# A change to a kernel

A Trainium2 kernel in raw Bass. Each change is traced through the code before it is run; then its result is given, and at the end why.

## The inputs

The reference program's inputs, by name, type and shape:

~~~text
L0_attn_x: float32 [4, 512, 128]
L0_attn_norm_w: float32 [128]
L0_attn_norm_b: float32 [128]
L0_attn_in_proj_w: float32 [772, 128]
L0_attn_conv_w: float32 [512, 4]
L0_attn_conv_b: float32 [512]
L0_attn_dt_bias: float32 [4]
L0_attn_A_log: float32 [4]
L0_attn_D: float32 [4]
L0_attn_rms_w: float32 [256]
L0_attn_out_proj_w: float32 [128, 256]
L0_ffn_gate_w: float32 [8, 128]
L0_ffn_w1: float32 [8, 128, 128]
L0_ffn_b1: float32 [8, 128]
L0_ffn_w2: float32 [8, 128, 128]
L0_ffn_b2: float32 [8, 128]
L0_ffn_w3: float32 [8, 128, 128]
L0_ffn_b3: float32 [8, 128]
L0_ffn_sw1: float32 [256, 128]
L0_ffn_sw2: float32 [256, 128]
L0_ffn_sw3: float32 [128, 256]
L0_c: float32 [4, 128]
L0_wmod: float32 [128, 768]
L1_attn_W_q: float32 [128, 128]
L1_attn_W_k: float32 [128, 128]
L1_attn_W_v: float32 [128, 128]
L1_attn_W_o: float32 [128, 128]
L1_ffn_Wr: float32 [128, 8]
L1_ffn_W1: float32 [8, 128, 512]
L1_ffn_W2: float32 [8, 512, 128]
L1_c: float32 [4, 128]
L1_wmod: float32 [128, 768]
~~~

## The kernel

This version passes the check below. Parts that the changes do not touch are left out, as marked.

~~~python
from contextlib import ExitStack
import concourse.bass as bass
from concourse import mybir
F32 = mybir.dt.float32
BF16 = mybir.dt.bfloat16
ALU = mybir.AluOpType
ACT = mybir.ActivationFunctionType
AX_X = mybir.AxisListType.X
P = 128
B, S, D = 4, 512, 128
TPB = S // P
NT = B * TPB
NTOK = B * S
# ... lines 14 to 18 left out
NH, DK = 16, 8
QG = NH // 4
# ... lines 21 to 27 left out
NEG = -1e30
# ... lines 29 to 43 left out
def offsets(fields):
    out, at = {}, 0
# ... lines 46 to 49 left out
def adaln_kernel(nc, x_in, mixw_in, moe0_in, attn_in, moe1_in, const_in, b3_in, bconst_in, kones_in, out, stop=9):
    with ExitStack() as ctx:
# ... lines 52 to 54 left out
        def sem(name):
            if name not in sems:
                sems[name] = ctx.enter_context(nc.semaphore(name))
            return sems[name]
        ps = ctx.enter_context(nc.psum_tensor("ps", [P, 8, 512], F32))
# ... lines 60 to 72 left out
        ident, identb = w["ident"], w["identb"]
        x = sb("x", [P, NT, D])
        xn = sb("xn", [P, NT, D])
        hT = sb("hT", [P, NTOK])
        siluc = sb("siluc", [P, 8])
        modT = sb("modT", [P, 6, 2, B])
        mod0 = sb("mod0", [P, B, 3 * D])
# ... lines 80 to 149 left out
        ar.at = later
        qaug = ar.take(2 * 8 * S, BF16).rearrange("p (k a t) -> p k a t", k=2, a=8)
        kaug = ar.take(2 * NH * S, BF16).rearrange("p (k a t) -> p k a t", k=2, a=NH)
        va = ar.take(2 * TPB * NH * 32).rearrange("p (k t h d) -> p k t h d", k=2, t=TPB, h=NH)
        used = Area(packed["moe0"], offsets(PACKS["moe0"])[1])
        ropet = used.take(4 * S).rearrange("p (k t) -> p k t", k=4)
        qk = used.take(2 * S).rearrange("p (k t) -> p k t", k=2)
        junk = used.take(2 * S, BF16).rearrange("p (k t) -> p k t", k=2)
        pc = ar.take(6 * S, BF16).rearrange("p (a i t) -> p a i t", a=2, i=3)
        pt = ar.take(3 * 2 * S).rearrange("p (k a t) -> p k a t", k=3, a=2)
        mx = ar.take(2 * 16).rearrange("p (k q j) -> p k q j", k=2, q=4)
        mres = ar.take(16).rearrange("p (q j) -> p q j", q=4)
        mpc = ar.take(2 * 48, BF16).rearrange("p (k q j i) -> p k q j i", k=2, q=4, j=4)
        mT = ar.take(2 * S, BF16).rearrange("p (k t) -> p k t", k=2)
        used = Area(packed["mixw"], offsets(PACKS["mixw"])[1])
        ot = used.take(S)
        rden = ar.take(16).rearrange("p (q j) -> p q j", q=4)
        at = ar.take(TPB * D).rearrange("p (q h d) -> p q h d", q=TPB, h=NH)
        aT = used.take(S)
        ao = used.take(S)
        ar.at = later
# ... lines 171 to 183 left out
        posu = sb("posu", [P, NT], mybir.dt.uint32)
        slots_x = nc.dram_tensor("slots_x", (NBLK * P, D), F32, kind="Internal").ap()
        slots_y = nc.dram_tensor("slots_y", (NBLK * P, D), F32, kind="Internal").ap()
        qkd = nc.dram_tensor("qk_parts", (B, 2, P, 3, S), BF16, kind="Internal").ap()
# ... lines 188 to 195 stand in the diff
            sp.dma_start(packed["mixw"][:, :], mixw_in).then_inc(sem("ld_mixw"), 16)
            sp.dma_start(packed["const"][:, :], const_in).then_inc(sem("ld_const"), 16)
            sp.dma_start(bconst[:, :], bconst_in).then_inc(sem("ld_bconst"), 16)
            sp.dma_start(packed["moe0"][:, :], moe0_in).then_inc(sem("ld_moe0"), 16)
            sp.dma_start(packed["attn"][:, :], attn_in).then_inc(sem("ld_attn"), 16)
            sp.wait_ge(sem("pool_const"), 3)
            sp.dma_start(slots_x.rearrange("(j p) d -> p j d", p=P), zeros[:, :].unsqueeze(1)
                         .to_broadcast([P, NBLK, D])).then_inc(sem("slots_clear"), 16)
            if stop >= 2:
                sp.wait_ge(sem("x1"), NT)
                sp.dma_start(b3f[:, :], b3_in.rearrange("p e d -> p (e d)")).then_inc(sem("ld_b3"), 16)
                sp.dma_start(packed["moe1"][:, :], moe1_in).then_inc(sem("ld_moe1"), 16)
            if stop >= 3:
# ... lines 209 to 230 stand in the diff
                    if g == 0 and b >= 2:
                        sp.wait_ge(sem("pv"), 32 * (b - 1))
# ... lines 233 to 240 stand in the diff
                sp.wait_ge(sem("stored"), 16)
                return
            sp.wait_ge(sem("scattered"), 16 * NT)
            slots = slots_x.rearrange("(j p) d -> p j d", p=P)
            for c, js in enumerate(BLOCK_GROUPS):
                sp.dma_start(xb[:, js, :], slots[:, js, :]).then_inc(sem(f"ld_blocks{c}"), 16)
            slots = slots_y.rearrange("(j p) d -> p j d", p=P)
            for c, js in enumerate(BLOCK_GROUPS):
                sp.wait_ge(sem("pr"), DENSE + js.stop)
                sp.dma_start(slots[:, js, :], ys[:, js, :]).then_inc(sem("ys_out"), 16)
            for b in range(B):
                sp.wait_ge(sem("x4"), b + 1)
                ts = slice(TPB * b, TPB * (b + 1))
                sp.dma_start(out[:, ts, :], x[:, ts, :]).then_inc(sem("stored"), 16)
            sp.wait_ge(sem("stored"), 16 * B)
        def ln_stats(v, k, src, b):
            for t in range(TPB * b, TPB * (b + 1)):
                v.bn_stats(st[:, k, t, :], src[:, t, :]).then_inc(sem("ln_stats"), 1)
# ... lines 259 to 262 left out
        def ln_rstd(pool, k, b):
# ... lines 264 to 267 left out
            pool.tensor_scalar(rs[:, k, ts], mv[:, k, ts, 1], EPS, None, ALU.add).then_inc(sem("ln_var"), 1)
            pool.wait_ge(sem("ln_var"), B * k + b + 1)
            pool.tensor_tensor(rs[:, k, ts], rs[:, k, ts], neghalf[:, ts], ALU.pow).then_inc(sem("ln_rstd"), 1)
        def ln_apply(v, k, src, dst, b):
            v.wait_ge(sem("ln_rstd"), B * k + b + 1)
            for t in range(TPB * b, TPB * (b + 1)):
                v.tensor_scalar(dst[:, t, :], src[:, t, :], mv[:, k, t, 0:1], rs[:, k, t:t + 1],
                                ALU.subtract, ALU.mult).then_inc(sem("ln_out"), 1)
        @block.gpsimd
        def _(pool):
# ... lines 278 to 288 left out
            for i in range(NT + 3):
# ... lines 290 to 298 left out
                    pool.tensor_tensor(Dx[:, k], x3, w["D"].unsqueeze(2).to_broadcast([P, HEADS, HP]),
                                       ALU.mult).then_inc(sem("Dx"), 1)
# ... lines 301 to 306 left out
                if 0 <= i - 2 < NT:
                    t = i - 2
                    pool.wait_ge(sem("ssq"), t + 1)
                    pool.tensor_scalar(rr[:, t:t + 1], ssq[:, t:t + 1], 1.0 / DI, EPS, ALU.mult,
                                       ALU.add).then_inc(sem("msq"), 1)
# ... lines 312 to 314 left out
                if 0 <= i - 3:
                    t = i - 3
                    pool.wait_ge(sem("o_gated"), t + 1)
                    pool.tensor_tensor(x[:, t, :], x[:, t, :], o[:, t % 2, :], ALU.add).then_inc(sem("x1"), 1)
# ... lines 319 to 327 left out
            def step(ins):
                m[0] += 1
                ins.then_inc(sem("b3_step"), 1)
                pool.wait_ge(sem("b3_step"), m[0])
            step(pool.memset(b3p[:, :, :], 0.0))
            step(pool.tensor_copy(b3c[:, 0], b3f[:, :]))
            step(pool.tensor_tensor(b3r[:, :], b3f[:, :], b3c[:, 0], ALU.subtract))
            step(pool.tensor_copy(b3c[:, 1], b3r[:, :]))
            step(pool.tensor_tensor(b3c[:, 2], b3r[:, :], b3c[:, 1], ALU.subtract))
            for i in range(3):
                rows = slice(32 * (i + 1), 32 * (i + 2))
                step(pool.tensor_copy(b3p[rows].rearrange("p e d -> p (e d)"), b3c[rows, i]))
            for i in range(32):
                n, e = divmod(i, E0)
# ... lines 342 to 345 left out
                else:
                    pool.wait_ge(sem("yacc"), i)
                    pool.tensor_tensor(yacc[:, ts], yacc[:, ts], pr[:, i % 2, :], ALU.add).then_inc(sem("yacc"), 1)
# ... lines 349 to 353 left out
            pool.memset(kaug[:, :, :, :], 0.0).then_inc(sem("kaug_clear"), 1)
            pool.memset(va[:, :, :, :, :], 0.0).then_inc(sem("va_clear"), 1)
            pool.wait_ge(sem("va_clear"), 1)
            pool.memset(va[:, :, :, :, DK:DK + 1], 1.0).then_inc(sem("va_clear"), 1)
# ... lines 358 to 372 stand in the diff
            if stop > 3:
                for b in range(B):
                    ln_rstd(pool, 4, b)
                pool.wait_ge(sem("posu"), 1)
# ... lines 377 to 387 left out
        def _(act):
            act.wait_ge(sem("ld_mixw"), 16)
            act.activation(siluc[:, :], w["cT"], ACT.Silu).then_inc(sem("siluc"), 1)
            for b in range(B):
                act.wait_ge(sem("ln_rstd"), b + 1)
                for t in range(TPB * b, TPB * (b + 1)):
                    act.activation(h[:, t, :], x[:, t, :], ACT.Identity, bias=nmean[:, t:t + 1])\
                        .then_inc(sem("h_centered"), 1)
                for t in range(TPB * b, TPB * (b + 1)):
                    act.wait_ge(sem("h_centered"), t + 1)
                    act.activation(h[:, t, :], h[:, t, :], ACT.Identity, scale=rs[:, 0, t:t + 1])\
                        .then_inc(sem("h_normed"), 1)
            for b in range(B):
                act.wait_ge(sem("mod0_ps"), b + 1)
                act.activation(mod0[:, b, :], ps[:, 1 + b, 0:384], ACT.Identity).then_inc(sem("mod0"), 1)
            for b in range(B):
                act.wait_ge(sem("mod1_ps"), b + 1)
                act.activation(mod1[:, b, :], ps[:, MOD1_BANK[b], :], ACT.Identity).then_inc(sem("mod0"), 1)
            for b in range(B):
                act.wait_ge(sem("xnT_ps"), b + 1)
                act.activation(hT[:, b * S:(b + 1) * S], ps[:, 6 + b % 2, :], ACT.Identity,
                               scale=w["norm_w"], bias=w["norm_b"]).then_inc(sem("hT"), 1)
            def to_tokens(b):
                for c in range(3):
                    m = 3 * b + c
                    act.wait_ge(sem("xs_ps"), m + 1)
                    src = ps[:, 6 + m % 2, :].rearrange("p (t d) -> p t d", t=TPB)
                    ts = slice(TPB * b, TPB * (b + 1))
                    dst = xs[:, ts, c * P:(c + 1) * P] if c < 2 else Bt[:, ts, :]
                    act.activation(dst, src, ACT.Identity).then_inc(sem("xs_tok"), 1)
# ... lines 418 to 450 left out
            for i in range(NT + 2):
# ... lines 452 to 460 left out
                if 0 <= i - 2:
# ... lines 462 to 465 left out
                    act.activation(yT[:, k].rearrange("p a s -> p (a s)"), ps[:, 6, k * 256:(k + 1) * 256],
                                   ACT.Identity).then_inc(sem("yT"), 1)
                    if t >= 1:
                        act.wait_ge(sem("ssq"), t)
                    act.activation(ysq[:, :], y[:, k, :], ACT.Square, accum_out=ssq[:, t:t + 1])\
# ... lines 471 to 473 left out
            def hT_evac(k, layer, scale, bias):
                for b in range(B):
                    act.wait_ge(sem("xnT_ps"), B * (k - 1) + b + 1)
                    act.activation(hT[:, b * S:(b + 1) * S], ps[:, 6 + b % 2, :], ACT.Identity,
                                   scale=modT[:, scale, layer, b:b + 1], bias=modT[:, bias, layer, b:b + 1])\
                        .then_inc(sem("hT"), 1)
# ... lines 480 to 482 left out
            for i in range(32):
                n, e = divmod(i, E0)
# ... lines 485 to 492 left out
                act.activation(s3[:, i % 2, :], ps[:, 4 + i % 2, :], ACT.Identity).then_inc(sem("s3"), 1)
# ... lines 494 to 496 left out
                    act.wait_ge(sem("sg"), j - 1)
                else:
                    act.wait_ge(sem("p2_ps"), 31 + j)
                act.activation(gT[:, j % 2, :], ps[:, 2 + j % 2, :], ACT.Silu).then_inc(sem("sh"), 1)
# ... lines 501 to 515 stand in the diff
                k = u % 2
                act.wait_ge(sem("st_ps"), u + 1)
                if u >= 3:
# ... lines 519 to 532 stand in the diff
                act.wait_ge(sem("xnT_ps"), B * 3 + b + 1)
                act.activation(hT[:, b * S:(b + 1) * S], ps[:, 6 + b % 2, :], ACT.Identity).then_inc(sem("hT"), 1)
            act.wait_ge(sem("top_diff"), 1)
            act.activation(rt[:, 10, :, 0], rt[:, 9, :, 0], ACT.Exp).then_inc(sem("top_exp"), 1)
# ... lines 537 to 542 left out
        def _(v):
# ... lines 544 to 551 left out
            def step(ins):
                n[0] += 1
                ins.then_inc(sem("mod_step"), 1)
                v.wait_ge(sem("mod_step"), n[0])
            step(v.tensor_copy(modT[:, :, :, :].rearrange("p c l b -> p (c l b)"), ps[:, 0, 0:48]))
            g = modT[:, 2:6:3].rearrange("p i l b -> p i (l b)")
            step(v.tensor_scalar(guard_tmp[:, 0], g, 0.0, -0.5, ALU.is_ge, ALU.add))
            step(v.scalar_tensor_tensor(out=guard_tmp[:, 1], in0=g, scalar=-1.0, in1=g, op0=ALU.mult, op1=ALU.max))
            step(v.scalar_tensor_tensor(out=g, in0=guard_tmp[:, 1], scalar=0.25, in1=guard_tmp[:, 0], op0=ALU.max,
                                        op1=ALU.mult))
            v.tensor_scalar(g, g, 2.0, None, ALU.mult).then_inc(sem("modT"), 1)
            v.tensor_scalar(modT[:, 1:5:3], modT[:, 1:5:3], 1.0, None, ALU.add).then_inc(sem("modT"), 1)
            for i in range(B + 3):
                if i < B:
                    b, ts = i, slice(TPB * i, TPB * (i + 1))
                    v.wait_ge(sem("h_normed"), TPB * (b + 1))
                    v.wait_ge(sem("mod0"), b + 1)
                    v.tensor_tensor(h[:, ts, :], h[:, ts, :], mod0[:, b, D:2 * D].unsqueeze(1)
                                    .to_broadcast([P, TPB, D]), ALU.mult).then_inc(sem("h_scaled"), 1)
                if 0 <= i - 1 < B:
                    b, ts = i - 1, slice(TPB * (i - 1), TPB * i)
                    v.wait_ge(sem("h_scaled"), b + 1)
                    v.tensor_tensor(h[:, ts, :], h[:, ts, :], mod0[:, b, 0:D].unsqueeze(1)
                                    .to_broadcast([P, TPB, D]), ALU.add).then_inc(sem("h"), 1)
# ... lines 576 to 583 left out
            def softplus():
# ... lines 585 to 610 left out
                for m, ins in enumerate(chain):
                    v.wait_ge(sem("dt_step"), m + 1)
                    ins().then_inc(sem("dt_step"), 1)
# ... lines 614 to 644 left out
            for i in range(NT + 3):
# ... lines 646 to 670 left out
                if 0 <= i - 1 < NT and 0 < (i - 1) % TPB < TPB - 1:
# ... lines 672 to 676 left out
                    v.tensor_tensor(prev[:, k], prev[:, k], stp, ALU.add).then_inc(sem("prev"), 1)
# ... lines 678 to 681 left out
                if 0 <= t < NT:
# ... lines 683 to 689 left out
                    v.tensor_tensor(y3, yd, Dx[:, k], ALU.add).then_inc(sem("y_a"), 1)
                    if c > 0:
                        v.tensor_tensor(Yo[:, :, :], yo, bc(eact[:, 0, t, :]), ALU.mult).then_inc(sem("y_b"), 1)
                if u >= 0:
# ... lines 694 to 697 left out
                    v.scalar_tensor_tensor(out=o[:, l, :], in0=ps[:, 7, P * (1 + l):P * (2 + l)],
                                           scalar=rr[:, u:u + 1], in1=h[:, u, :], op0=ALU.mult,
                                           op1=ALU.add).then_inc(sem("o_sum"), 1)
                if 0 <= t < NT:
                    v.wait_ge(sem("y_a"), t + 1)
                    if c > 0:
                        v.wait_ge(sem("y_b"), 2 * (3 * b + c - 1) + 1)
                        v.tensor_tensor(y3, y3, Yo[:, :, :], ALU.add).then_inc(sem("y_b"), 1)
# ... lines 706 to 725 left out
            def rstep(ins):
                nr[0] += 1
                ins.then_inc(sem("route"), 1)
# ... lines 729 to 741 left out
            v.tensor_tensor(q[0], logits, bc8(one[2]), ALU.subtract).then_inc(sem("gate_shifted"), 1)
# ... lines 743 to 771 left out
            def product(i):
# ... lines 773 to 777 left out
                v.scalar_tensor_tensor(out=pr[:, i % 2, :], in0=ps[:, 6 + i % 2, :], scalar=w["b2"][:, e:e + 1],
                                       in1=s3[:, i % 2, :], op0=ALU.add, op1=ALU.mult).then_inc(sem("pr"), 1)
# ... lines 780 to 793 left out
            for n in range(B):
# ... lines 795 to 797 left out
                v.tensor_tensor(yacc[:, ts], yacc[:, ts], ps[:, Z_BANK[n], :], ALU.add).then_inc(sem("y0_sum"), 1)
# ... lines 799 to 801 left out
            for n in range(B):
                tt = slice(TPB * n, TPB * (n + 1))
                v.wait_ge(sem("y0T_ps"), n + 1)
                v.tensor_tensor(x[:, tt, :], x[:, tt, :], ps[:, 4 + n % 2, :].rearrange("p (t d) -> p t d", t=TPB),
                                ALU.add).then_inc(sem("x2"), 1)
            if stop == 2:
                return
            for b in range(B):
                v.wait_ge(sem("x2"), b + 1)
                ln_stats(v, 3, x, b)
# ... lines 812 to 912 stand in the diff
                return
            for b in range(B):
                v.wait_ge(sem("x3"), b + 1)
                ln_stats(v, 4, x, b)
                ln_moments(v, 4, b)
            for b in range(B):
                ln_apply(v, 4, x, xn, b)
                ts = slice(TPB * b, TPB * (b + 1))
                for i, op in ((2, ALU.mult), (1, ALU.add)):
# ... lines 922 to 935 left out
            rstep(v.tensor_tensor_scan(flat[1], w["segment"], flat[0], 0.0, ALU.mult, ALU.add))
            rstep(v.tensor_tensor(d[2], d[1][:, :, NT - 1:NT].to_broadcast([P, E1, NT]),
                                  w["full"].unsqueeze(1).to_broadcast([P, E1, NT]), ALU.is_gt))
            rstep(v.tensor_reduce(nblk[:, 0, :].unsqueeze(2), d[2], AX_X, ALU.add))
            rstep(v.tensor_tensor_scan(nblk[:, 1, :], ones[:, 0:E1], nblk[:, 0, :], 0.0, ALU.mult, ALU.add))
            rstep(v.tensor_tensor(nblk[:, 2, :], nblk[:, 1, :], nblk[:, 0, :], ALU.subtract))
            rstep(v.tensor_tensor(d[3], d[1], d[0], ALU.subtract))
            rstep(v.scalar_tensor_tensor(out=d[4], in0=nblk[:, 2, :].unsqueeze(2).to_broadcast([P, E1, NT]),
                                         scalar=float(P), in1=d[3], op0=ALU.mult, op1=ALU.add))
            rstep(v.tensor_tensor(d[4], d[4], rank, ALU.add))
            rstep(v.tensor_tensor(d[5], d[4], q[5].rearrange("p t e -> p e t"), ALU.mult))
            rstep(v.tensor_reduce(pos, d[5].rearrange("p e t -> p t e"), AX_X, ALU.add))
            v.tensor_scalar(posu[:, :], pos[:, :, 0], -1.0, None, ALU.add).then_inc(sem("posu"), 1)
# ... lines 949 to 955 left out
            v.tensor_tensor(rt[:, 9, :, 0], rt[:, 8, :, 0], rt[:, 2, :, 0], ALU.subtract).then_inc(sem("top_diff"), 1)
# ... lines 957 to 977 left out
            for b in range(B):
# ... lines 979 to 985 left out
                v.tensor_tensor(x[:, ts, :], x[:, ts, :], yt[:, ts, :], ALU.add).then_inc(sem("x4"), 1)
        @block.tensor
        def _(pe):
# ... lines 989 to 1002 left out
            for b in range(B):
                if b == 3:
                    pe.wait_ge(sem("mod0"), 1)
                for n, c in enumerate((2, 3, 4, 5)):
                    mm = pe.matmul(ps[:, MOD1_BANK[b], n * D:(n + 1) * D], modT[:, c, 1, b:b + 1].to_broadcast([P, P]),
                                   ident, start=True, stop=True)
                mm.then_inc(sem("mod1_ps"), 1)
            def transposes(k, b):
                pe.wait_ge(sem("ln_out"), NT * (k - 1) + TPB * (b + 1))
                if b >= 2:
                    pe.wait_ge(sem("hT"), B * (k - 1) + b - 1)
# ... lines 1014 to 1016 left out
            pe.wait_ge(sem("mod0"), 2 * B)
# ... lines 1018 to 1031 left out
            for b in range(B):
                pe.wait_ge(sem("hT"), b + 1)
# ... lines 1034 to 1046 left out
                if b == 0:
                    pe.wait_ge(sem("hT"), B)
# ... lines 1049 to 1126 left out
            def logits(k, weights, name):
                for b in range(B):
                    pe.wait_ge(sem("hT"), B * (k - 1) + b + 1)
# ... lines 1130 to 1187 left out
            def shared_out(j):
                n, i = divmod(j, 2)
# ... lines 1190 to 1194 left out
            for j in range(8):
                n, i = divmod(j, 2)
# ... lines 1197 to 1200 left out
                pe.matmul(ps[:, 2 + j % 2, :], w["sw1"][:, i * P:(i + 1) * P], hT[:, ts], start=True,
                          stop=True).then_inc(sem("sa_ps"), 1)
                pe.matmul(ps[:, 4 + j % 2, :], w["sw2"][:, i * P:(i + 1) * P], hT[:, ts], start=True,
# ... lines 1204 to 1207 left out
            for n in range(B):
# ... lines 1209 to 1211 left out
                for i in range(TPB):
                    mm = pe.transpose(ps[:, 4 + n % 2, i * P:(i + 1) * P], yacc[:, n * S + i * P:n * S + (i + 1) * P],
                                      ident)
                mm.then_inc(sem("y0T_ps"), 1)
            if stop == 2:
                return
            pe.wait_ge(sem("ld_attn"), 16)
            pe.wait_ge(sem("y0"), B)
            for b in range(B):
# ... lines 1221 to 1240 stand in the diff
                                   stop=True)
# ... lines 1242 to 1258 stand in the diff
                mm.then_inc(sem("ring_ps"), 1)
            def scores_T(u):
                s, i = divmod(u, 8)
                b, g = divmod(s, QG)
                kt, jp = 3 - i // 2, i % 2
                n = S - kt * P
                if i == 0:
                    pe.wait_ge(sem(f"m_rows{s % 2}"), 32 * (s // 2 + 1))
                if u >= 2:
                    pe.wait_ge(sem("probs"), u - 1)
                for hh in range(2):
                    bank = 4 + 2 * (u % 2) + hh
                    pe.matmul(ps[:, bank, 0:P], identb, w["causal"], start=True, stop=True)
                    mm = pe.matmul(ps[:, bank, 0:n], kaug[0:KM, b % 2, 4 * g + 2 * jp + hh, kt * P:(kt + 1) * P],
# ... lines 1273 to 1279 stand in the diff
                n = S - kt * P
                if i == 0 and s >= 1:
                    pe.wait_ge(sem("ot"), s)
                pe.wait_ge(sem("probs"), u + 1)
                pe.wait_ge(sem("va"), b + 1)
                for hh in range(2):
                    j = 2 * jp + hh
                    mm = pe.matmul(ps[32 * j:32 * j + 32, 3, kt * P:S], va[:, b % 2, kt, 4 * g + j, :],
                                   pt[:, u % 3, hh, 0:n], start=(kt == 3), stop=True, skip_group_check=True)
# ... lines 1289 to 1329 stand in the diff
            pe.wait_ge(sem("probs"), 128)
            pe.wait_ge(sem("ld_moe1"), 16)
            for b in range(B):
                pe.wait_ge(sem("h4"), b + 1)
# ... lines 1334 to 1341 left out
            for i in range(-1, NBLK + 2):
                if 0 <= i + 1 < NBLK:
                    j = i + 1
                    for c, js in enumerate(BLOCK_GROUPS):
# ... lines 1346 to 1349 left out
                    pe.transpose(ps[:, 2 + j % 2, 0:P], xb[:, j, :], ident).then_inc(sem("xT_ps"), 1)
# ... lines 1351 to 1358 left out
                if 0 <= i - 1 < NBLK:
# ... lines 1360 to 1363 left out
                    for q in range(4):
                        mm = pe.transpose(ps[:, 4 + j % 2, q * P:(q + 1) * P], gs[:, j % 2, q * P:(q + 1) * P], ident)
# ... lines 1366 to 1377 left out
def shape_constants():
# ... lines 1379 to 1384 left out
    cos = np.cos(ang)[:, d // 2].T
    sin = np.sin(ang)[:, d // 2].T * np.where(d % 2 == 0, -1.0, 1.0)[:, None]
    mask = np.zeros((P, 4 * P), np.float32)
# ... lines 1388 to 1412 left out
def lay_out(i):
    import numpy as np
    a = {k: np.asarray(v) for k, v in i.items()}
    def rows(v):
# ... lines 1417 to 1470 left out
~~~

## The check

Each version is built for the chip and then run in the instruction-level simulator with its race detector on. The run must end, and the outputs must be finite and agree with the reference within bounds. A version can fail by a data race, a semaphore race, a deadlock, NaN or inf, wrong values, a read of memory that it has not written, or a refusal by the build. The simulator fills memory that was never written with NaN and refuses most reads of bytes that still belong to an earlier tile. The race detector takes semaphore waits and drains, with what follows from them, as order. Queue order serves between TensorE's matmuls and transposes, except in the row-tile case below; on another engine it does not order a compute instruction's write after an earlier compute instruction's read, whatever the distance. It also counts as data races, when nothing orders them, two engines on one PSUM bank and 32-partition quadrant, reads included; two matmuls from different row tiles of one tiling mode into one bank and quadrant; and two Pool instructions in which different Q7 cores both read or both write the same 16 partitions, the cores being counted from each operand's start partition. A wait on an engine's compute instruction covers its earlier compute instructions. Most reads of SBUF or PSUM bytes last written under another tensor's name are refused, padding included.

## Change 1, to the kernel above

~~~diff
--- before.py
+++ after.py
@@ -188,8 +188,36 @@
         block = ctx.enter_context(nc.Block())
         FINAL = {1: NT, 2: B, 3: B, 9: B}
         BLOCK_GROUPS = [slice(j, min(j + 6, NBLK)) for j in range(0, NBLK, 6)]
-        def modrow(i):
-            return mod0[:, :, i * D:(i + 1) * D]
+        RING = 3
+        ring = []
+        def first_pass_unit(i):
+            return 3 - i // 4, i % 4
+        def ring_projection(b, j):
+            ring.append(((("rope", b, j), ("rope", 4 * b + j + 1)) if j < 4 else (("va", b), ("va", b + 1))))
+        for b in (0, 1):
+            for j in range(5):
+                ring_projection(b, j)
+        for it in range(-2, 17):
+            for i in range(8):
+                if it + 2 < 16:
+                    for n in (2 * i, 2 * i + 1):
+                        ring.append((("mx", it + 2, n), ("mx", 16 * (it + 2) + n + 1)))
+                if i == 2 and 0 <= it + 1 < 16:
+                    ring.append((("mT", it + 1), ("mT", it + 2)))
+                if i == 3 and 0 <= it - 1:
+                    ring.append((("oT", it - 1), ("at", it)))
+                if i == 5 and it >= 4 and it % 4 == 0:
+                    ring.append((("aT", it // 4 - 1), ("aT", it // 4)))
+                if i == 7 and it >= 4 and it % 4 == 0:
+                    ring.append((("ao", it // 4 - 1), ("ao", it // 4)))
+                if it in (2, 6) and i % 2 == 0:
+                    ring_projection((it + 6) // 4, i // 2)
+                if it in (4, 8) and i == 6:
+                    ring_projection((it + 4) // 4, 4)
+        ring_at = {item: n for n, (item, _) in enumerate(ring)}
+        def ring_read(engine, *item):
+            engine.wait_ge(sem("ring_ps"), ring_at[item] + 1)
+            return ring_at[item] % RING
         @block.sync
         def _(sp):
             sp.dma_start(x[:, :, :], x_in).then_inc(sem("ld_x"), 16)
@@ -209,22 +237,24 @@
                 sp.wait_ge(sem("kaug_clear"), 1)
                 for k in range(2):
                     sp.dma_start(kaug[KR:KM, k, :, :], kones_in).then_inc(sem("k_ones"), 16)
-                def relayout(b):
-                    sp.wait_ge(sem("parts"), 2 * (b + 1))
-                    for a in range(2):
-                        sp.dma_start(qkd[b, a], pc[:, a]).then_inc(sem("parts_out"), 16)
-                    sp.wait_ge(sem("parts_out"), 32 * (b + 1))
-                    if b >= 2:
+                def parts_out(b, a):
+                    sp.wait_ge(sem("parts"), 2 * b + a + 1)
+                    sp.dma_start(qkd[b, a], pc[:, a]).then_inc(sem(f"parts_out{a}"), 16)
+                def relayout(b, a):
+                    sp.wait_ge(sem(f"parts_out{a}"), 16 * (b + 1))
+                    if b >= 2 and a == 0:
                         sp.wait_ge(sem("pv"), 8 * 4 * (b - 1))
                     for hh in range(2):
                         for c in range(PIECES):
                             rows = slice((hh * PIECES + c) * DK, (hh * PIECES + c + 1) * DK)
-                            for a, (dst, part) in enumerate(((qaug[rows, b % 2, :, :], (0, 0, 0, 1, 1, 2)[c]),
-                                                             (kaug[rows, b % 2, hh::2, :], (0, 1, 2, 0, 1, 0)[c]))):
-                                src = qkd[b, a, :, part, :].rearrange("(r h d) t -> h d r t", h=2, d=DK)[hh]
-                                sp.dma_start(dst, src).then_inc(sem(f"aug{b % 2}"), 16)
-                relayout(0)
-                relayout(1)
+                            part = ((0, 0, 0, 1, 1, 2), (0, 1, 2, 0, 1, 0))[a][c]
+                            dst = kaug[rows, b % 2, hh::2, :] if a else qaug[rows, b % 2, :, :]
+                            src = qkd[b, a, :, part, :].rearrange("(r h d) t -> h d r t", h=2, d=DK)[hh]
+                            sp.dma_start(dst, src).then_inc(sem(f"aug{b % 2}"), 16)
+                for b in range(2):
+                    for a in range(2):
+                        parts_out(b, a)
+                        relayout(b, a)
                 for s in range(NT):
                     sp.wait_ge(sem("mT"), s + 1)
                     b, g = divmod(s, QG)
@@ -233,8 +263,11 @@
                     for i in range(2):
                         sp.dma_start(qaug[KR:KM, b % 2, 2 * g + i, :], mT[6 * i:6 * i + 6, s % 2, :])\
                             .then_inc(sem(f"m_rows{s % 2}"), 16)
-                    if s in (5, 9):
-                        relayout((s - 1) // 4 + 1)
+                    if s in (4, 8):
+                        parts_out(s // 4 + 1, 0)
+                        parts_out(s // 4 + 1, 1)
+                        relayout(s // 4 + 1, 0)
+                        relayout(s // 4 + 1, 1)
             if stop < 9:
                 sp.wait_ge(sem("x_final"), FINAL[stop])
                 sp.dma_start(out, x[:, :, :]).then_inc(sem("stored"), 16)
@@ -358,15 +391,19 @@
             for b in range(B):
                 ln_rstd(pool, 3, b)
             for b in range(B):
-                for a in range(2):
-                    i = 2 * b + a
+                for i in (2 * b, 2 * b + 1):
+                    a = i % 2
                     pool.wait_ge(sem("rope"), 2 * (i + 1))
                     if i >= 2:
                         pool.wait_ge(sem("parts"), i - 1)
                     pool.tensor_tensor(qk[:, a, :], ropet[:, 2 * a, :], ropet[:, 2 * a + 1, :], ALU.add)\
                         .then_inc(sem("qk"), 1)
+                for i in (2 * b, 2 * b + 1):
+                    a = i % 2
                     pool.wait_ge(sem("part_hi"), i + 1)
                     pool.tensor_tensor(qk[:, a, :], qk[:, a, :], pc[:, a, 0, :], ALU.subtract).then_inc(sem("res"), 1)
+                for i in (2 * b, 2 * b + 1):
+                    a = i % 2
                     pool.wait_ge(sem("part_mid"), i + 1)
                     pool.tensor_tensor(pc[:, a, 2, :], qk[:, a, :], pc[:, a, 1, :], ALU.subtract)\
                         .then_inc(sem("parts"), 1)
@@ -501,15 +538,14 @@
             if stop == 2:
                 return
             hT_evac(3, 1, 1, 0)
-            def parts(b):
-                for a in range(2):
-                    i = 2 * b + a
-                    act.wait_ge(sem("qk"), i + 1)
-                    if b >= 1:
-                        act.wait_ge(sem("parts_out"), 32 * b)
-                    act.activation(pc[:, a, 0, :], qk[:, a, :], ACT.Identity).then_inc(sem("part_hi"), 1)
-                    act.wait_ge(sem("res"), i + 1)
-                    act.activation(pc[:, a, 1, :], qk[:, a, :], ACT.Identity).then_inc(sem("part_mid"), 1)
+            def part_hi(b, a):
+                act.wait_ge(sem("qk"), 2 * b + a + 1)
+                if b >= 1:
+                    act.wait_ge(sem(f"parts_out{a}"), 16 * b)
+                act.activation(pc[:, a, 0, :], qk[:, a, :], ACT.Identity).then_inc(sem("part_hi"), 1)
+            def part_mid(b, a):
+                act.wait_ge(sem("res"), 2 * b + a + 1)
+                act.activation(pc[:, a, 1, :], qk[:, a, :], ACT.Identity).then_inc(sem("part_mid"), 1)
             def probs(u):
                 kt = 3 - (u % 8) // 2
                 n = S - kt * P
@@ -519,14 +555,35 @@
                     act.wait_ge(sem("pv"), u - 2)
                 act.activation(pt[:, u % 3, :, 0:n], ps[:, 4 + 2 * k:6 + 2 * k, 0:n], ACT.Exp,
                                scale=ATT_SCALE).then_inc(sem("probs"), 1)
-            parts(0)
-            parts(1)
-            for it in range(-2, 16):
-                if it in (4, 8):
-                    parts(it // 4 + 1)
-                if it >= 0:
-                    for i in range(8):
+            for b in range(2):
+                for a in range(2):
+                    part_hi(b, a)
+                for a in range(2):
+                    part_mid(b, a)
+            for it in range(-2, 17):
+                for i in range(8):
+                    if 0 <= it < 16:
                         probs(8 * it + i)
+                    if i == 0 and it >= 1:
+                        s = it - 1
+                        act.wait_ge(sem("pv"), 8 * (s + 1))
+                        if s >= 1:
+                            act.wait_ge(sem("at"), s)
+                        act.activation(ot[:, :], ps[:, 3, :], ACT.Identity).then_inc(sem("ot"), 1)
+                    if i == 2 and 0 <= it + 1 < 16:
+                        s = it + 1
+                        k = ring_read(act, "mT", s)
+                        if s >= 2:
+                            act.wait_ge(sem(f"m_rows{s % 2}"), 32 * (s // 2))
+                        act.activation(mT[0:12, s % 2, :], ps[0:12, k, 0:256].bitcast(BF16), ACT.Identity)\
+                            .then_inc(sem("mT"), 1)
+                    if i == 5 and it >= 4 and it % 4 == 0:
+                        k = ring_read(act, "aT", it // 4 - 1)
+                        act.activation(aT[:, :], ps[:, k, :], ACT.Identity).then_inc(sem("aT"), 1)
+                    if it in (3, 7) and i in (1, 2):
+                        part_hi((it + 5) // 4, i - 1)
+                    if it in (3, 7) and i in (4, 5):
+                        part_mid((it + 5) // 4, i - 4)
             if stop == 3:
                 return
             for b in range(B):
@@ -812,101 +869,89 @@
                 ln_moments(v, 3, b)
             for b in range(B):
                 ln_apply(v, 3, x, xn, b)
-            ring = [0]
-            def ring_wait():
-                ring[0] += 1
-                v.wait_ge(sem("ring_ps"), ring[0])
-                return (ring[0] - 1) % 2
-            def projections(b):
-                for a in range(2):
-                    for half, table in enumerate(("cos", "sin")):
-                        k = ring_wait()
-                        if b >= 1:
-                            v.wait_ge(sem("qk"), 2 * (b - 1) + a + 1)
-                        v.tensor_tensor(ropet[:, 2 * a + half, :], ps[:, k, :], w[table], ALU.mult)\
-                            .then_inc(sem("rope"), 1)
-                k = ring_wait()
+            def rope(b, j):
+                k = ring_read(v, "rope", b, j)
+                if b >= 1:
+                    v.wait_ge(sem("qk"), 2 * (b - 1) + j // 2 + 1)
+                v.tensor_tensor(ropet[:, j, :], ps[:, k, :], w[("cos", "sin")[j % 2]], ALU.mult)\
+                    .then_inc(sem("rope"), 1)
+            def values(b):
+                k = ring_read(v, "va", b)
                 v.wait_ge(sem("va_clear"), 2)
                 if b >= 2:
                     v.wait_ge(sem("pv"), 32 * (b - 1))
                 v.tensor_copy(va[:, b % 2, :, :, 0:DK], ps[:, k, :].rearrange("p (t h d) -> p t h d", t=TPB, h=NH))\
                     .then_inc(sem("va"), 1)
-            def maxima(s):
-                def unit(i):
-                    qt, j = divmod(i, 4)
-                    n = P * (qt + 1)
-                    k = ring_wait()
-                    if i == 0 and s >= 2:
-                        v.wait_ge(sem("m_parts"), 4 * (s - 1))
-                    if 16 * s + i >= 2:
-                        v.wait_ge(sem("mx"), 16 * s + i - 1)
-                    v.tensor_tensor_reduce(out=junk[:, i % 2, 0:n], in0=ps[:, k, 0:n], in1=w["mask"][:, (3 - qt) * P:4 * P],
-                                           scale=1.0, scalar=3 * NEG, op0=ALU.add, op1=ALU.max,
-                                           accum_out=mx[:, s % 2, qt, j:j + 1]).then_inc(sem("mx"), 1)
-                return unit
-            def max_parts(s):
+            def maximum(s, i):
+                qt, j = first_pass_unit(i)
+                n = P * (qt + 1)
+                k = ring_read(v, "mx", s, i)
+                if i == 0 and s >= 2:
+                    v.wait_ge(sem("m_parts"), 4 * (s - 1))
+                if 16 * s + i >= 2:
+                    v.wait_ge(sem("mx"), 16 * s + i - 1)
+                v.tensor_tensor_reduce(out=junk[:, i % 2, 0:n], in0=ps[:, k, 0:n], in1=w["mask"][:, (3 - qt) * P:4 * P],
+                                       scale=1.0, scalar=3 * NEG, op0=ALU.add, op1=ALU.max,
+                                       accum_out=mx[:, s % 2, qt, j:j + 1]).then_inc(sem("mx"), 1)
+            def max_parts(s, step):
                 k = s % 2
-                v.wait_ge(sem("mx"), 16 * (s + 1))
-                v.tensor_scalar(mpc[:, k, :, :, 0], mx[:, k], -1.0, None, ALU.mult).then_inc(sem("m_parts"), 1)
-                v.wait_ge(sem("m_parts"), 4 * s + 1)
-                v.scalar_tensor_tensor(out=mres[:, :, :], in0=mx[:, k], scalar=-1.0, in1=mpc[:, k, :, :, 0],
-                                       op0=ALU.mult, op1=ALU.subtract).then_inc(sem("m_parts"), 1)
-                v.wait_ge(sem("m_parts"), 4 * s + 2)
-                v.tensor_copy(mpc[:, k, :, :, 1], mres[:, :, :]).then_inc(sem("m_parts"), 1)
-                v.wait_ge(sem("m_parts"), 4 * s + 3)
-                v.tensor_tensor(mpc[:, k, :, :, 2], mres[:, :, :], mpc[:, k, :, :, 1], ALU.subtract)\
-                    .then_inc(sem("m_parts"), 1)
-            def mT_evac(s):
-                k = ring_wait()
-                if s >= 2:
-                    v.wait_ge(sem(f"m_rows{s % 2}"), 32 * (s // 2))
-                v.tensor_copy(mT[0:12, s % 2, :], ps[0:12, k, 0:256].bitcast(BF16)).then_inc(sem("mT"), 1)
-            def o_evac(s):
-                v.wait_ge(sem("pv"), 8 * (s + 1))
-                if s >= 1:
-                    v.wait_ge(sem("oT_ps"), s)
-                v.tensor_copy(ot[:, :], ps[:, 3, :]).then_inc(sem("ot"), 1)
+                if step == 0:
+                    v.wait_ge(sem("mx"), 16 * (s + 1))
+                else:
+                    v.wait_ge(sem("m_parts"), 4 * s + step)
+                if step == 0:
+                    ins = v.tensor_scalar(mpc[:, k, :, :, 0], mx[:, k], -1.0, None, ALU.mult)
+                elif step == 1:
+                    ins = v.scalar_tensor_tensor(out=mres[:, :, :], in0=mx[:, k], scalar=-1.0, in1=mpc[:, k, :, :, 0],
+                                                 op0=ALU.mult, op1=ALU.subtract)
+                elif step == 2:
+                    ins = v.tensor_copy(mpc[:, k, :, :, 1], mres[:, :, :])
+                else:
+                    ins = v.tensor_tensor(mpc[:, k, :, :, 2], mres[:, :, :], mpc[:, k, :, :, 1], ALU.subtract)
+                ins.then_inc(sem("m_parts"), 1)
             def o_norm(s):
                 b, g = divmod(s, QG)
-                o4 = ps[:, 2, :].rearrange("p (q j d) -> p q j d", q=4, j=4)
-                v.wait_ge(sem("oT_ps"), s + 1)
+                k = ring_read(v, "oT", s)
+                o4 = ps[:, k, :].rearrange("p (q j d) -> p q j d", q=4, j=4)
                 if s >= 1:
                     v.wait_ge(sem("at"), s)
                 v.reciprocal(rden[:, :, :], o4[:, :, :, DK]).then_inc(sem("rden"), 1)
                 v.wait_ge(sem("rden"), s + 1)
                 if g == 0 and b >= 1:
-                    v.wait_ge(sem("aT_ps"), b)
+                    v.wait_ge(sem("aT"), b)
                 v.tensor_tensor(at[:, :, 4 * g:4 * g + 4, :], o4[:, :, :, 0:DK],
                                 rden[:, :, :].unsqueeze(3).to_broadcast([P, 4, 4, DK]), ALU.mult).then_inc(sem("at"), 1)
             def attn_out(b):
-                v.wait_ge(sem("aT_ps"), b + 1)
-                v.tensor_copy(aT[:, :], ps[:, 2, :]).then_inc(sem("aT"), 1)
-                v.wait_ge(sem("ao_ps"), b + 1)
+                k = ring_read(v, "ao", b)
                 tt = slice(TPB * b, TPB * (b + 1))
                 v.tensor_tensor(ao[:, :].rearrange("p (t d) -> p t d", t=TPB),
-                                ps[:, 2, :].rearrange("p (t d) -> p t d", t=TPB),
+                                ps[:, k, :].rearrange("p (t d) -> p t d", t=TPB),
                                 mod1[:, b, 0:D].unsqueeze(1).to_broadcast([P, TPB, D]), ALU.mult).then_inc(sem("ao"), 1)
                 v.wait_ge(sem("ao"), b + 1)
                 v.tensor_tensor(x[:, tt, :], x[:, tt, :], ao[:, :].rearrange("p (t d) -> p t d", t=TPB), ALU.add)\
                     .then_inc(sem("x3"), 1)
-            projections(0)
-            projections(1)
-            for it in range(-2, 16):
-                if it in (4, 8):
-                    projections(it // 4 + 1)
-                if 0 <= it + 1 < 16:
-                    mT_evac(it + 1)
-                if it + 2 < 16:
-                    unit = maxima(it + 2)
-                    for i in range(8):
-                        unit(2 * i)
-                        unit(2 * i + 1)
-                    max_parts(it + 2)
-                if it >= 0:
-                    o_evac(it)
-                    o_norm(it)
-                    if it % QG == QG - 1:
-                        attn_out(it // QG)
+            for b in range(2):
+                for j in range(4):
+                    rope(b, j)
+                values(b)
+            for it in range(-2, 17):
+                for i in range(8):
+                    if it + 2 < 16:
+                        maximum(it + 2, 2 * i)
+                    if i < 2 and 0 <= it + 1 < 16:
+                        max_parts(it + 1, 2 * i)
+                    if it + 2 < 16:
+                        maximum(it + 2, 2 * i + 1)
+                    if i < 2 and 0 <= it + 1 < 16:
+                        max_parts(it + 1, 2 * i + 1)
+                    if i == 3 and 0 <= it - 1:
+                        o_norm(it - 1)
+                    if i == 7 and it >= 4 and it % 4 == 0:
+                        attn_out(it // 4 - 1)
+                    if it in (2, 6) and i % 2 == 0:
+                        rope((it + 6) // 4, i // 2)
+                    if it in (4, 8) and i == 6:
+                        values((it + 4) // 4)
             if stop == 3:
                 v.wait_ge(sem("x3"), B)
                 v.nop().then_inc(sem("x_final"), B)
@@ -1221,20 +1266,18 @@
                 transposes(3, b)
             pe.wait_ge(sem("hT"), B * 3)
             pe.wait_ge(sem("x2"), B)
-            ring = [0]
-            read = []
-            def ring_bank(name, count):
-                if len(read) >= 2:
-                    pe.wait_ge(sem(read[-2][0]), read[-2][1])
-                read.append((name, count))
-                return (len(read) - 1) % 2
-            def projections(b):
-                for a, n in enumerate("qk"):
-                    for half in range(2):
-                        k = ring_bank("rope", 4 * b + 2 * a + half + 1)
-                        pe.matmul(ps[:, k, :], w[f"w{n}" + "s" * half], hT[:, b * S:(b + 1) * S], start=True,
-                                  stop=True).then_inc(sem("ring_ps"), 1)
-                k = ring_bank("va", b + 1)
+            def ring_bank(*item):
+                n = ring_at[item]
+                if n >= RING:
+                    reader, count = ring[n - RING][1]
+                    pe.wait_ge(sem(reader), count)
+                return n % RING
+            def project(b, j):
+                k = ring_bank("rope", b, j)
+                pe.matmul(ps[:, k, :], w[("wq", "wqs", "wk", "wks")[j]], hT[:, b * S:(b + 1) * S], start=True,
+                          stop=True).then_inc(sem("ring_ps"), 1)
+            def project_values(b):
+                k = ring_bank("va", b)
                 for i in range(TPB):
                     t = TPB * b + i
                     mm = pe.matmul(ps[:, k, i * P:(i + 1) * P], hT[:, t * P:(t + 1) * P], w["wv"], start=True,
@@ -1242,17 +1285,17 @@
                 mm.then_inc(sem("ring_ps"), 1)
             def scores(s, i):
                 b, g = divmod(s, QG)
-                qt, j = divmod(i, 4)
+                qt, j = first_pass_unit(i)
                 n = P * (qt + 1)
                 if g == 0 and i == 0:
                     pe.wait_ge(sem(f"aug{b % 2}"), 16 * 24 * (b // 2 + 1))
                     pe.wait_ge(sem("k_ones"), 32)
-                k = ring_bank("mx", 16 * s + i + 1)
+                k = ring_bank("mx", s, i)
                 pe.matmul(ps[:, k, 0:n], qaug[0:KR, b % 2, 2 * g + j // 2, qt * P:(qt + 1) * P],
                           kaug[0:KR, b % 2, 4 * g + j, 0:n], start=True, stop=True).then_inc(sem("ring_ps"), 1)
             def maxima_T(s):
                 pe.wait_ge(sem("m_parts"), 4 * (s + 1))
-                k = ring_bank("mT", s + 1)
+                k = ring_bank("mT", s)
                 for qt in range(4):
                     mm = pe.transpose(ps[0:12, k, 64 * qt:64 * (qt + 1)].bitcast(BF16),
                                       mpc[:, s % 2, qt].rearrange("p j i -> p (j i)"), identb)
@@ -1273,7 +1316,7 @@
                                    qaug[0:KM, b % 2, 2 * g + jp, kt * P:S], start=False, stop=True,
                                    skip_group_check=True)
                 mm.then_inc(sem("st_ps"), 1)
-            def values(u):
+            def weighted_values(u):
                 s, i = divmod(u, 8)
                 b, g = divmod(s, QG)
                 kt, jp = 3 - i // 2, i % 2
@@ -1289,41 +1332,48 @@
                 mm.then_inc(sem("pv"), 1)
             def o_T(s):
                 pe.wait_ge(sem("ot"), s + 1)
-                if s >= 1:
-                    pe.wait_ge(sem("at"), s)
+                k = ring_bank("oT", s)
                 for qt in range(4):
-                    mm = pe.transpose(ps[:, 2, qt * P:(qt + 1) * P], ot[:, qt * P:(qt + 1) * P], ident)
-                mm.then_inc(sem("oT_ps"), 1)
+                    mm = pe.transpose(ps[:, k, qt * P:(qt + 1) * P], ot[:, qt * P:(qt + 1) * P], ident)
+                mm.then_inc(sem("ring_ps"), 1)
+            def a_T(b):
+                pe.wait_ge(sem("at"), 4 * (b + 1))
+                k = ring_bank("aT", b)
+                for qt in range(4):
+                    mm = pe.transpose(ps[:, k, qt * P:(qt + 1) * P], at[:, qt].rearrange("p h d -> p (h d)"), ident)
+                mm.then_inc(sem("ring_ps"), 1)
             def attn_out(b):
-                pe.wait_ge(sem("at"), 4 * (b + 1))
+                pe.wait_ge(sem("aT"), b + 1)
+                k = ring_bank("ao", b)
                 for qt in range(4):
-                    mm = pe.transpose(ps[:, 2, qt * P:(qt + 1) * P], at[:, qt].rearrange("p h d -> p (h d)"), ident)
-                mm.then_inc(sem("aT_ps"), 1)
-                pe.wait_ge(sem("aT"), b + 1)
-                for qt in range(4):
-                    mm = pe.matmul(ps[:, 2, qt * P:(qt + 1) * P], aT[:, qt * P:(qt + 1) * P], w["wo"], start=True,
+                    mm = pe.matmul(ps[:, k, qt * P:(qt + 1) * P], aT[:, qt * P:(qt + 1) * P], w["wo"], start=True,
                                    stop=True)
-                mm.then_inc(sem("ao_ps"), 1)
-            projections(0)
-            projections(1)
-            for it in range(-2, 16):
-                if it in (4, 8):
-                    projections(it // 4 + 1)
-                if 0 <= it + 1 < 16:
-                    maxima_T(it + 1)
+                mm.then_inc(sem("ring_ps"), 1)
+            for b in range(2):
+                for j in range(4):
+                    project(b, j)
+                project_values(b)
+            for it in range(-2, 17):
                 for i in range(8):
                     if it + 2 < 16:
                         scores(it + 2, 2 * i)
                         scores(it + 2, 2 * i + 1)
-                    if it >= 0:
+                    if 0 <= it < 16:
                         scores_T(8 * it + i)
-                        if i >= 1:
-                            values(8 * it + i - 1)
-                if it >= 0:
-                    values(8 * it + 7)
-                    o_T(it)
-                    if it % QG == QG - 1:
-                        attn_out(it // QG)
+                    if 0 <= 8 * it + i - 1 < 128:
+                        weighted_values(8 * it + i - 1)
+                    if i == 2 and 0 <= it + 1 < 16:
+                        maxima_T(it + 1)
+                    if i == 3 and 0 <= it - 1:
+                        o_T(it - 1)
+                    if i == 5 and it >= 4 and it % 4 == 0:
+                        a_T(it // 4 - 1)
+                    if i == 7 and it >= 4 and it % 4 == 0:
+                        attn_out(it // 4 - 1)
+                    if it in (2, 6) and i % 2 == 0:
+                        project((it + 6) // 4, i // 2)
+                    if it in (4, 8) and i == 6:
+                        project_values((it + 4) // 4)
             if stop == 3:
                 return
             pe.wait_ge(sem("ao"), B)
~~~

### Trace

**Step 1. Hunks.**
- Shared prelude: removes `modrow`; adds `RING = 3`, a static list `ring`, the index `ring_at` and `ring_read`. PSUM banks 0, 1, 2; semaphore `ring_ps`.
- Sync: `relayout` splits by `a`, with semaphores `parts_out0/1`; later batches move from s = 5, 9 to s = 4, 8.
- Pool: the same three operations per `i`, grouped by stage, on `qk`, `pc`, `ropet`.
- Scalar: `part_hi` and `part_mid` are split; it takes over the evacuations of `ot`, `mT`, `aT`; loop to 17.
- Vector: `rope`, `values`, `maximum`, stepped `max_parts`, `o_norm`, `attn_out`; `first_pass_unit` takes qt = 3 first.
- Tensor: `oT`, `aT`, `ao` join the ring; `weighted_values` lags one unit across iterations; `o_T(s)` runs at it = s+1.

**Step 2. Does PE issue in list order?** Per (it, i) the list gives mx, mx, mT (i=2), oT (i=3), aT (i=5), ao (i=7), then rope or va. PE calls `scores` twice, then `maxima_T`, `o_T`, `a_T`, `attn_out`, `project`, `project_values` under the same conditions. At it=2, (2+6)//4 = 2 and i//2 = 0..3; at it=6, batch 3; va at it=4 gives 2, at it=8 gives 3. At it=16 only oT 15, aT 3, ao 3 remain. `ring_at[item] + 1` is therefore the true count.

**Step 3. Are the release counts right?** rope 4b+j+1, va b+1, mx 16s+n+1, mT s+1. For oT the entry is ("at", it) with s = it-1, so s+1; the second instruction of `o_norm` raises `at`, so the wait also covers the reciprocal. aT and ao give b+1. Item n waits for the reader of n-3, the last user of the bank.

**Step 4. First use of bank 2.** It now happens at item 2, much earlier than the old `o_T(0)`. Scalar read it in phase two through `act.activation(gT..., ps[:, 2 + j % 2, :]`. PE has passed `pe.wait_ge(sem("hT"), B * 3)`, raised later on Scalar's strict FIFO, and `x2` ≥ B for Vector. Both old readers are covered.

**Step 5. `mpc` after the evacuation moved.** Vector formerly waited on the mT transpose itself; what now protects `mpc[:, s%2]` from `maxima_T(s-2)`? Step 0 of s runs at it=s-1. Before it comes `maximum(s+1, 0)`, whose `ring_read` lies past mT(s-2), issued at it=s-3. For s=15 no maximum runs at it=14, but `maximum(15, 15)` at it=13 waits past mT(13), issued at it=12. MATMULs complete in program order, so the write is safe.

**Step 6. `mx`, `mres`, `junk`.** Step 0 waits mx ≥ 16(s+1), steps 1–3 wait 4s+1, +2, +3. Step 1 overwrites `mres` after its wait at 4s+1, which exceeds step 3 of s-1. `maximum(s,0)` waits m_parts ≥ 4(s-1), which is step 3 of s-2, run at it=s-3. The wait is met before `max_parts(s-1)`, with no cycle. Reversed qt uses n = 512 first and the mask slice from 0; the `mx[..., qt, j]` slot follows qt.

**Step 7. `ot` and bank 3.** At it=1, i=0 Scalar runs probs(8), waits pv ≥ 8, then writes `ot`. PE has at i=0 scores_T(8) and weighted_values(7); weighted_values(8), at i=1, waits ot ≥ 1. For s ≥ 1 `act.wait_ge(sem("at"), s)` implies PE read `ot` for s-1. Last trip: weighted_values(127) at it=16, i=0; pv=128; ot=16; `o_T(15)` at i=3. The circle never closes on itself.

**Step 8. `mT`, `aT`, `at`.** For s ≥ 2, mT waits m_rows 32·(s//2), so the DMAs of s-2 have landed; s=2 waits 32. ScalarE may read bf16 PSUM, and the output is in SBUF. Writing aT(b) waits a ring count past attn_out(b-1) on PE. `at` for g=0 waits `aT` ≥ b, whose evacuation follows PE's transpose of the old contents.

**Step 9. Parts pipeline.** Pool batch 0: qk 1, 2; res after part_hi 1, 2; parts after part_mid 1, 2. Scalar runs hi, hi, mid, mid, so both sides advance. Batch 1 qk(2) needs parts ≥ 1, qk(3) needs parts ≥ 2, both issued. `part_hi(1,a)` waits parts_out{a} ≥ 16, protecting `pc` from the DMA; the pool write of `pc[:, a, 2]` follows part_mid and inherits it. All Pool operands of these three operations start at partition 0, so each core keeps its partitions.

**Step 10. Sync at s=4: can it hang?** Scalar makes the batch 2 parts at it=3 (i=1, 2, 4, 5), from ropes of it=2. Sync issues m_rows of s=4, then parts_out(2,·), then `relayout(2, 0)` waits pv ≥ 32. PE reaches that at it=4, i=0, after scores_T(32), whose m_rows were already issued. m_rows of s=5 are needed at it=5. For s=8: pv ≥ 64 at it=8, i=0, after scores_T(64) with m_rows of s=8 issued. Scores(8,0) at it=6 waits aug0 ≥ 768: 24 DMAs a batch, 12 per `a`, agrees. pv counts also cover all reads of the qaug/kaug slot, since PE completes in order; a=1 follows a=0's wait in Sync's order.

**Step 11. Cross-engine ring waits.** After mT at i=2 come mx6, mx7, oT (+3), which waits `mT`; Scalar got there needing only scores_T at i=2. In it=4, va is aT+3 and waits `aT` of i=5, also earlier. mx10 is oT+3, and `o_norm` at i=3 precedes maximum 8. `values(2)` waits pv ≥ 32, reached at i=0 of the same it. The tail mT15, oT13, oT14, oT15, aT3, ao3 waits only on earlier readers.

**Step 12. Same-engine reuse on Vector.** `rden` is guarded by at ≥ s. `ao` for b=3 follows the add that read b=2; the `mx` self-waits of it=13 cover that add. `ropet` rewrites wait qk 2(b-1)+j//2+1, the pool read of that half.

**Step 13. Leaving the phase.** PE's wait on `ao` ≥ B covers Vector, and it has waited for aT and ot; probs 128 covers banks 4–7. Whether `modrow` is called in a left-out line cannot be seen; the printed uses slice `mod0` directly. The 12-partition activation without an explicit bias is a form no other printed line shows; the Trainium skill does not say how the builder supplies that bias, though immediates exist.

**Step 14. Weighing.** No fault emerged. The riskiest new access is Vector's rewrite of `mpc` with mT evacuated elsewhere, closed by `k = ring_read(v, "mx", s, i)`. The next is the earlier relayout, closed by m_rows preceding it in Sync's order. The forecast is that the version will pass, the remaining doubt resting on unseen lines.

Verdict before the run: it passes the check (chance of passing: 88 in 100).

### Result

The version passed the check.

## Why change 1 passed

A near version failed with a semaphore race:

~~~text
SemaphoreRace: SP (I-146) waits for semaphore $114 parts_out >= 80, which can be met by SP (I-142) (incremented it to 80) and also by SP (I-144) (incremented it to 96): on hardware the wait may pass after either.
~~~

From that version to this one:

~~~diff
--- before.py
+++ after.py
@@ -240,7 +240,7 @@
                 def parts_out(b, a):
                     sp.wait_ge(sem("parts"), 2 * b + a + 1)
-                    sp.dma_start(qkd[b, a], pc[:, a]).then_inc(sem("parts_out"), 16)
+                    sp.dma_start(qkd[b, a], pc[:, a]).then_inc(sem(f"parts_out{a}"), 16)
                 def relayout(b, a):
-                    sp.wait_ge(sem("parts_out"), 16 * (2 * b + a + 1))
+                    sp.wait_ge(sem(f"parts_out{a}"), 16 * (b + 1))
                     if b >= 2 and a == 0:
                         sp.wait_ge(sem("pv"), 8 * 4 * (b - 1))
@@ -542,5 +542,5 @@
                 act.wait_ge(sem("qk"), 2 * b + a + 1)
                 if b >= 1:
-                    act.wait_ge(sem("parts_out"), 16 * (2 * b - 1 + a))
+                    act.wait_ge(sem(f"parts_out{a}"), 16 * b)
                 act.activation(pc[:, a, 0, :], qk[:, a, :], ACT.Identity).then_inc(sem("part_hi"), 1)
             def part_mid(b, a):
~~~

The easiest place to break is batches 2 and 3. There `parts_out(s // 4 + 1, 0)` and `parts_out(s // 4 + 1, 1)` are issued back to back, before either `relayout`.

In the near version both DMAs raised `parts_out`. For b=2, a=0 the wait was 16·(4+0+1) = 80. Four earlier DMAs account for 64, so either of the two in flight could supply the next 16. The message says this: 80 "can be met by" I-142 and also by I-144.

The passing version keeps them apart with `.then_inc(sem(f"parts_out{a}"), 16)` and waits for `16 * (b + 1)`, which is 48 for b=2. Only the b=0, 1 and 2 DMAs have been issued on `parts_out0` by then. The b=3 one follows at s=8, after that wait. Batches 0 and 1 alternate `parts_out` and `relayout`, so each DMA is waited for before the next.

Scalar's wait for `16 * b` is also unambiguous, because DMA b needs `parts`, which needs `part_hi(b, a)`.

The rule is in the message and in the Trainium skill's DMA page: two DMAs in flight on one semaphore can fill each other's count. On a chip the near version could likely let `relayout` read `qkd` before it landed; not run.

The trace in hindsight. The forecast was right, but no step tested the risk that the near version shows. Step 9 treats the `parts_out{a}` wait only as protection of `pc`, and step 10 passes from "then parts_out(2,·)" to the `pv` wait without asking which DMAs can meet the `parts_out{a}` count.

Step 11 is false as a general count: "After mT at i=2 come mx6, mx7, oT (+3)". At it=2 and 6 a rope item follows mT, so mx7 is mT+3 and oT is mT+4. Likewise "mx10 is oT+3" fails there, where the rope of i=4 is oT+3. The order still holds.

Step 13 left `modrow` callers and the missing bias open; the pass settles that the build and simulator accept both.

To carry over. When a change issues two DMAs back to back and then waits for the first alone, list every DMA in flight on that semaphore at that wait, and check that only the intended one can complete the count.
